# Far-phase projection search: write-out of the found rows moved to the scalar queue, accumulator clearing and PE filler matmuls reworked

A Trainium2 kernel in raw Bass, reviewed for correctness before it was run.

## The reference

~~~python
import numpy as np
import jax
import jax.numpy as jnp
def _softmax(x, axis=-1):
    return jax.nn.softmax(x, axis=axis)
def _gelu(x):
    return jax.nn.gelu(x, approximate=True)
def _silu(x):
    return jax.nn.silu(x)
def _sigmoid(x):
    return jax.nn.sigmoid(x)
def _layernorm(x, axis=-1, eps=1e-05):
    m = jnp.mean(x, axis=axis, keepdims=True)
    v = jnp.var(x, axis=axis, keepdims=True)
    return (x - m) / jnp.sqrt(v + eps)
def _scatter_add(tgt, idx, src, axis=0):
    return tgt.at[idx].add(src)
def _segment_sum(src, seg, n):
    return jax.ops.segment_sum(src, seg, n)
kernel_name = 'mk_gnn_resnorm_d2_gnn_r8_336cfc'
def setup_inputs(seed: int=0):
    np.random.seed(seed)
    _w = jnp.asarray
    def _rec_inputs():
        import jax
        import jax.numpy as jnp
        _gk = jax.random.key(seed)
        x = -0.000202 + 1 * jax.random.normal(jax.random.fold_in(_gk, 1), (12500, 64), jnp.float32)
        src = jax.random.randint(jax.random.fold_in(_gk, 2), (400000,), 0, 12500, jnp.int32)
        dst = jnp.minimum((12500 * jax.random.uniform(jax.random.fold_in(_gk, 3), (400000,)) ** 2.0).astype(jnp.int32), 99999)
        _o = jnp.argsort(dst, stable=True)
        src = src[_o]
        dst = dst[_o]
        edge_attr_64 = -2.25437e-05 + 0.999858 * jax.random.normal(jax.random.fold_in(_gk, 12), (400000, 64), jnp.float32)
        edge_type_32 = jax.random.randint(jax.random.fold_in(_gk, 13), (400000,), 0, 32, jnp.int32)
        return (x, src, dst, edge_attr_64, edge_type_32)
    x, src, dst, edge_attr_64, edge_type_32 = _rec_inputs()
    def _L0_gnn_setup():
        import jax, jax.numpy as jnp
        import numpy as np
        NEG_SLOPE = 0.01
        N, E, D, R = (12500, 125000, 64, 32)
        key = jax.random.key(seed)
        ks = jax.random.split(key, 8)
        return {'nfeat': jax.random.normal(ks[0], (N, D), dtype=jnp.float32), 'efeat': jax.random.normal(ks[1], (E, D), dtype=jnp.float32), 'src': jax.random.randint(ks[2], (E,), 0, N, dtype=jnp.int32), 'dst': jax.random.randint(ks[3], (E,), 0, N, dtype=jnp.int32), 'etype': jax.random.randint(ks[4], (E,), 0, R, dtype=jnp.int32), 'relation_weight': jax.random.normal(ks[5], (R, D, D), dtype=jnp.float32) * 0.05, 'res_w1': jax.random.normal(ks[6], (D, D), dtype=jnp.float32) * 0.05, 'res_w2': jax.random.normal(ks[7], (D, D), dtype=jnp.float32) * 0.05}
    _L0_gnn_all = _L0_gnn_setup()
    _L0_gnn_in = {k: v for k, v in _L0_gnn_all.items() if k in ('relation_weight', 'res_w1', 'res_w2')}
    del _L0_gnn_all
    def _L1_gnn_setup():
        import jax, jax.numpy as jnp
        import numpy as np
        key = jax.random.key(seed)
        k1, k2, k3 = jax.random.split(key, 3)
        N_SRC, N_DST, E, D = (12500, 12500, 200000, 64)
        h = jax.random.normal(k1, (N_SRC, D), dtype=jnp.float32)
        src_idx = jax.random.randint(k2, (E,), 0, N_SRC, dtype=jnp.int32)
        dst_idx = jax.random.randint(k3, (E,), 0, N_DST, dtype=jnp.int32)
        return {'h': h, 'src_idx': src_idx, 'dst_idx': dst_idx, 'num_src': N_SRC, 'num_dst': N_DST}
    _L1_gnn_all = _L1_gnn_setup()
    _L1_gnn_in = {k: v for k, v in _L1_gnn_all.items() if k in ()}
    del _L1_gnn_all
    return {'x': x, 'src': src, 'dst': dst, 'edge_attr_64': edge_attr_64, 'edge_type_32': edge_type_32, 'L0_gnn_relation_weight': _L0_gnn_in['relation_weight'], 'L0_gnn_res_w1': _L0_gnn_in['res_w1'], 'L0_gnn_res_w2': _L0_gnn_in['res_w2']}
def reference(x, src, dst, edge_attr_64, edge_type_32, L0_gnn_relation_weight, L0_gnn_res_w1, L0_gnn_res_w2):
    import jax
    import jax.numpy as jnp
    def _L0_gnn_ref(nfeat, efeat, src, dst, etype, relation_weight, res_w1, res_w2):
        import jax, jax.numpy as jnp
        import numpy as np
        NEG_SLOPE = 0.01
        N, D = nfeat.shape
        h = nfeat
        h_proj = jnp.einsum('nd,rde->rne', h, relation_weight)
        t_r = h_proj[etype, src]
        h_r = h_proj[etype, dst]
        att = jnp.sum(t_r * jnp.tanh(h_r + efeat), axis=-1)
        seg_max = jax.lax.stop_gradient(jax.ops.segment_max(att, dst, num_segments=N))
        att_exp = jnp.exp(att - seg_max[dst])
        denom = jax.ops.segment_sum(att_exp, dst, num_segments=N)
        a = att_exp / denom[dst]
        msg = h[src] * a[:, None]
        h_nb = jax.ops.segment_sum(msg, dst, num_segments=N)
        out = jax.nn.leaky_relu((h + h_nb) @ res_w1.T, NEG_SLOPE) + jax.nn.leaky_relu(h * h_nb @ res_w2.T, NEG_SLOPE)
        return out
    def _L1_gnn_ref(h, src_idx, dst_idx, num_src, num_dst):
        import jax, jax.numpy as jnp
        import numpy as np
        ones = jnp.ones(src_idx.shape[0], dtype=h.dtype)
        out_deg = jnp.clip(jax.ops.segment_sum(ones, src_idx, num_segments=num_src), 1.0)
        in_deg = jnp.clip(jax.ops.segment_sum(ones, dst_idx, num_segments=num_dst), 1.0)
        norm_src = out_deg ** (-1.0)
        norm_dst = in_deg ** (-1.0)
        feat_src = h * norm_src[:, None]
        msgs = feat_src[src_idx]
        rst = jax.ops.segment_sum(msgs, dst_idx, num_segments=num_dst)
        return rst * norm_dst[:, None]
    x = _layernorm(x + _L0_gnn_ref(x, edge_attr_64, src, dst, edge_type_32, L0_gnn_relation_weight, L0_gnn_res_w1, L0_gnn_res_w2), axis=-1)
    x = _layernorm(x + _L1_gnn_ref(x, src, dst, 12500, 12500), axis=-1)
    return x
_drawn_inputs = setup_inputs
def setup_inputs(seed=0):
    import zlib
    import numpy as np
    out = dict(_drawn_inputs(seed))
    spreads = {}
    factors = {}
    for name, (base, spread) in spreads.items():
        noise = np.random.default_rng([zlib.crc32(name.encode()), seed]).standard_normal(out[name].shape)
        drawn = base * np.exp(spread * noise) if base else spread * noise
        out[name] = jnp.asarray(drawn.astype(out[name].dtype))
    for name, factor in factors.items():
        out[name] = (out[name] * factor).astype(out[name].dtype)
    return out
~~~

## The kernel before

This version passed the check below.

Parts that the change does not touch are left out, as marked.

~~~python
import concourse.bass as bass
from concourse import mybir
from contextlib import ExitStack
F32 = mybir.dt.float32
BF16 = mybir.dt.bfloat16
I32 = mybir.dt.int32
U8 = mybir.dt.uint8
ALU = mybir.AluOpType
ACT = mybir.ActivationFunctionType
AX = mybir.AxisListType
P = 128
N, E, D, R = 12500, 400000, 64, 32
T = E // P
G = 25
CHUNKS = T // G
PAIRS = CHUNKS // 2
NB = -(-N // P)
NPAD = NB * P
TAILROWS = N - (NB - 1) * P
GB = 7
GROUPS = NB // GB
PB = 2 * GB
W = D + 1
RW = D + 2
BIG = 1.0e30
EPS = 1.0e-5
SLOPE = 0.01
PAIR_ROWS = R // 2
VECS = 3
KEYS = 4 * R
MT = 5 * G
FAR = 55
TPP = (CHUNKS - FAR) // 5
TILES = P * TPP
WINDOWS = NPAD // 4
STEPS = TILES - 1 + N // 4
K = 15
PER = 6
BLOCKS = PER * FAR
UC = -(-(BLOCKS * K + 1) // P)
KSLOTS, WSLOTS = 4, 3
ALL_TILES = E // MT
PLACES = -(-(ALL_TILES - 1 + N) // P)
LOW = P
ROW = 2 * ((MT + 1) // 2) + MT
QUARTS, UNITS = 2, 16
QU, UU = P // QUARTS, P // UNITS
MADE = "made by the program itself, in these bounds"
assert T * P == E and NB * P >= N and G * CHUNKS == T and GB * GROUPS == NB and GROUPS % 2 == 0
assert PLACES % 2 == 1 and ALL_TILES * MT == E and ALL_TILES % P == 0
assert KEYS == P and BLOCKS * K >= STEPS and FAR % 5 == 0 and FAR % 2 == 1 and PER % 2 == 0 and PER % WSLOTS == 0
def later(count):
    return not (isinstance(count, int) and count == 0)
def in_rows(v, rows, n):
# ... lines 55 to 77 left out
def attention_nodes(nc, sb, ps, sem, res_w1, res_w2, x, xs, ident, iota_row, pool_past, node_end, valid, key, tail,
                    count_s, sums0, yf):
    with ExitStack() as c:
        DEEP = 4
# ... lines 82 to 100 left out
        BANK = 512
# ... lines 102 to 129 left out
        ALL = len(turns)
# ... lines 131 to 133 left out
        with nc.Block() as block:
# ... lines 135 to 153 left out
            def _(dve):
                link = Steps(dve, vstep)
                SETUP = 2
# ... lines 157 to 343 left out
def mean_nodes(nc, sb, ps, sem, xs, iota_row, pool_past, node_end, valid, key, tail, count_d, sums1, out):
    with ExitStack() as c:
# ... lines 346 to 362 left out
        with nc.Block() as block:
# ... lines 364 to 383 left out
            def _(dve):
                link = Steps(dve, vstep)
                SETUP, PER_PAIR = 2, 2 * 8
                def stage(g, s):
                    nc.vector.tensor_copy(idx[:, s, :], node_end[:, bass.ds(g * GB, GB)]).then_inc(staged, 1)
                nc.vector.memset(eps[:, :], EPS).then_inc(eps_ready, 1)
                link.then(nc.vector.tensor_copy(shifted[:, :], key[:, :]))
# ... lines 391 to 453 left out
def neighbour_sums(nc, sb, ps, sem, src, dst, yf, iota_row, ident, upto, ones, pool_past, head_place, key, tail,
                   tile_rows, place_list, sums1):
    with ExitStack() as c:
# ... lines 457 to 481 left out
        TILE_OF = ALL_TILES // P
        HALF_ROW = (MT + 1) // 2
# ... lines 484 to 490 left out
        BANK = 512
        UB = 2
# ... lines 493 to 510 left out
        with nc.Block() as block:
# ... lines 512 to 653 left out
            def _(pe):
# ... lines 655 to 680 left out
                def sums(j, s, h0, h1):
                    if h0 == 0 and (not isinstance(j, int) or j >= 2):
                        pe.wait_ge(run_ready, j - 1)
                    for h in range(h0, h1):
# ... lines 685 to 688 left out
                def share(i):
                    return 0 if i < 1 else -(-NB * i // (UNITS - 1))
                def group(j, s, first=False, final=False):
                    if not final:
                        turn_keys(j + 1, 1 - s)
# ... lines 694 to 700 left out
                pe.wait_ge(rest_ready, 2)
                pe.sem_inc(pe_past, 1)
                group(1, 1)
                group(2, 0)
# ... lines 705 to 711 left out
def gnn_program(nc, x, src, dst, edge_attr, etype, rel_w, res_w1, res_w2, out):
    ctx = ExitStack()
    with ctx:
        def sb(c, name, shape, dt=F32):
            return c.enter_context(nc.sbuf_tensor(name, shape, dt))
        def ps(c, name, shape):
            return c.enter_context(nc.psum_tensor(name, shape, F32))
        def sem(c, name):
            return c.enter_context(nc.semaphore(name))
        early_sems = []
        def early_sem(name):
            early_sems.append(nc.alloc_semaphore(name=name))
            return early_sems[-1]
        table = nc.dram_tensor("table", ((NPAD + 4 * 3) * PAIR_ROWS, VECS * D), F32).ap()
        sums0 = nc.dram_tensor("sums0", (E, RW), F32).ap()
        sums1 = nc.dram_tensor("sums1", (P * PLACES, D), F32).ap()
        tile_rows = nc.dram_tensor("tile_rows", (ALL_TILES, ROW), F32).ap()
        place_list = nc.dram_tensor("place_list", (16 + P * PLACES + 16,), I32).ap()
        table_vec = table.rearrange("a (b d) -> (a b) d", b=VECS)
        tile_keys = nc.dram_tensor("tile_keys", (TILES, MT), F32).ap()
        step_keys = nc.dram_tensor("step_keys", (UC * P, MT), U8).ap()
        cum_list = nc.dram_tensor("cum_list", (16 + UC * P,), I32).ap()
        pe_list = nc.dram_tensor("pe_list", (BLOCKS * 16,), U8).ap()
        sp_list = nc.dram_tensor("sp_list", (BLOCKS * 2,), I32).ap()
        proj_d = nc.dram_tensor("proj_d", (P, TILES + 16, D), F32).ap()
# ... lines 737 to 762 left out
        head_next = sb(lists, "head_next", [P, 1], I32)
        pe_tab = sb(lists, "pe_tab", [1, BLOCKS * 16], U8)
        sp_tab = sb(lists, "sp_tab", [1, BLOCKS * 2], I32)
        src_v, dst_v, type_v = (v.rearrange("(p t) -> p t", p=P) for v in (src, dst, etype))
        def edge_rows(link, c, s, both):
            at = bass.ds(c * G, G)
            at_d = bass.ds(c * G + 1, G)
            nc.vector.tensor_scalar(odd[:, s, :], type_sb[:, at], 1, None, ALU.bitwise_and)
            link.then(nc.vector.tensor_scalar(half[:, :], type_sb[:, at], 1, None, ALU.logical_shift_right))
# ... lines 772 to 781 left out
        with ExitStack() as c1:
            SLOTS = 4
            POOL_DUP, ACT_DUP = 6, 3
            DVE_DUP = PAIR_ROWS - POOL_DUP - ACT_DUP
            FIRST = 4
# ... lines 787 to 793 left out
            QUART = R * D // 4
# ... lines 795 to 799 left out
            LAST, CUT = N - (P - 1) * NB, P - 16
# ... lines 801 to 811 left out
            BLANK = 12 * PAIR_ROWS * VECS * D // P
            LP, LB = BLOCKS // 5, 5
            TILE_OF = T // MT
            SEARCH = 14
            SEARCH_AT = {0: 2, 1: 3, 3: 4}
            NK = TPP * MT
# ... lines 818 to 885 left out
            END = NB // SLOTS
            with nc.Block() as block:
                @block.sync
                def _(sp):
# ... lines 890 to 901 left out
                    def store(b, s, i):
                        sp.wait_ge(dup_ready, b + 1)
                        for k in range(4):
                            sp.wait_ge(taken[k], b + 1)
                        sp.dma_start(table_by_part[:, bass.ds(b, 1), :],
                                     rows[:, s:s + 1, :, :].rearrange("p o r c -> p o (r c)")).then_inc(stored[s], 16)
                    opening(sp, store, False)
                    sp.dma_start(src_sb[:, 0:T], src_v).then_inc(idx_in, 16)
                    with nc.allow_non_contiguous_dma(reason="one number of each partition"):
# ... lines 911 to 923 left out
                    for v, at in enumerate((16, 17, 1)):
                        sp.dma_start(cum_at[:, v, :, :],
                                     cum_list[at:at + BLOCKS * K].rearrange("(p b j) -> p b j", b=LB, j=K)).then_inc(cum_in, 16)
                    part(sp, store, 14, 18)
                    sp.wait_ge(lists_ready, 1)
# ... lines 929 to 932 left out
                    sp.dma_start(pe_tab[:, :], pe_list.unsqueeze(0)).then_inc(lists_in, 16)
                    sp.dma_start(sp_tab[:, :], sp_list.unsqueeze(0)).then_inc(lists_in, 16)
                    part(sp, store, 20, 22)
                    sp.wait_ge(kk_ready, 1)
# ... lines 937 to 945 left out
                def _(pool):
# ... lines 947 to 950 left out
                    def duplicate(b, s, i):
                        if later(b):
                            pool.wait_ge(xbT_ready, b)
                        pool.sem_inc(pool_past, 1)
                        pool.tensor_copy(xb[:, :, :], xs[:, bass.ds(b, 1), :].to_broadcast([P, 2, D])).then_inc(xb_ready, 1)
                        if later(i):
                            pool.wait_ge(stored[s], 16 * i)
                        pool.sem_inc(pool_past, 1)
                        pool.tensor_copy(rows[:, s, PAIR_ROWS - POOL_DUP:PAIR_ROWS, D:2 * D],
                                         xs[:, bass.ds(b, 1), :].to_broadcast([P, POOL_DUP, D])).then_inc(dup_ready, 1)
                    opening(pool, duplicate)
                    pool.iota(tile_no[:, :], [[1, TPP]], base=1, channel_multiplier=TPP,
# ... lines 963 to 972 left out
                    def find(v):
                        q = v // SEARCH
                        if v == 0:
                            pool.wait_ge(last_ready, 1)
                            pool.sem_inc(pool_past, 1)
                            pool.wait_ge(keys_out, 16)
                            pool.sem_inc(pool_past, 1)
                        if q >= 2 and v % SEARCH == 0:
                            pool.wait_ge(searched, q - 1)
                            pool.sem_inc(pool_past, 1)
                        pool.indirect_dma_start(
                            out=found_dst[:, q % 2, v % SEARCH, :], out_offset=None, in_=dst_tiles,
                            in_offset=bass.IndirectOffsetOnAxis(ap=last_i[:, v:v + 1], axis=0)).then_inc(dst_in[q % 2], 16)
                    def step_key(u):
                        if u == 0:
                            pool.wait_ge(cum_ready, 1)
                            pool.sem_inc(pool_past, 1)
                            pool.wait_ge(marks_mm, 1)
                            pool.sem_inc(pool_past, 1)
                        pool.indirect_dma_start(
                            out=kk[:, u, :], out_offset=None, in_=tile_keys,
# ... lines 994 to 1003 left out
                    pool.wait_ge(idx_in, 64)
                    pool.sem_inc(pool_past, 1)
                    pool.indirect_dma_start(
                        out=sample[:, :], out_offset=None, in_=x,
# ... lines 1008 to 1010 left out
                def _(pe):
                    pe.wait_ge(const_done, 1)
                    def transpose_x(b, k):
                        pe.wait_ge(xb_ready, b + 1)
                        pe.sem_inc(pe_past, 1)
                        nc.tensor.transpose(ps_x[k][:, :], xb[:, :, :].rearrange("p a d -> p (a d)"), ident[:, :]).then_inc(xT_ready, 1)
                    def project(b, s, i):
                        if not (isinstance(b, int) and b == NB - 1):
                            transpose_x(b + 1, (s + 1) % 2)
                        pe.wait_ge(xbT_ready, b + 1)
                        if not later(b):
                            pe.wait_ge(w_in, 64)
                        for k in range(4):
                            if later(b):
                                pe.wait_ge(taken[k], b)
                            u, h = k // 2, k % 2
# ... lines 1027 to 1029 left out
                    transpose_x(0, 0)
                    opening(pe, project, False)
                    part(pe, project, 1, 5)
                    pe.wait_ge(hots_ready, 1)
# ... lines 1034 to 1053 left out
                def take_out(engine, copy, k, b, s, i):
                    engine.wait_ge(proj_ready[k], b + 1)
                    if later(i):
                        engine.wait_ge(stored[s], 16 * i)
                    copy(rows[:, s, 4 * k:4 * k + 4, :].rearrange("p q (v e) -> p q v e", e=D)[:, :, 0:VECS:2, :],
                         ps_p[k][:, :].rearrange("p (q v e) -> p q v e", q=4, v=2)).then_inc(taken[k], 1)
                @block.vector
                def _(dve):
# ... lines 1062 to 1070 left out
                    def quarters(b, s, i):
                        take_out(dve, nc.vector.tensor_copy, 0, b, s, i)
                        nc.vector.tensor_copy(rows[:, s, 0:DVE_DUP, D:2 * D],
                                              xs[:, bass.ds(b, 1), :].to_broadcast([P, DVE_DUP, D]))
                        take_out(dve, nc.vector.tensor_copy, 2, b, s, i)
                    opening(dve, quarters)
# ... lines 1077 to 1158 left out
                    PIECE = -(-UC // 4)
# ... lines 1160 to 1183 left out
                def _(act):
# ... lines 1185 to 1189 left out
                    def quarters(b, s, i):
# ... lines 1191 to 1193 left out
                        nc.scalar.copy(rows[:, s, DVE_DUP:DVE_DUP + ACT_DUP, D:2 * D],
                                       xs[:, bass.ds(b, 1), :].to_broadcast([P, ACT_DUP, D]))
                        take_out(act, nc.scalar.copy, 3, b, s, i)
                    take_x(0, 0, 0)
# ... lines 1198 to 1202 left out
        with ExitStack() as c2:
# ... lines 1204 to 1212 left out
            WH = (W + 1) // 2
            BANK = 512
            banks = ps(c2, "banks", [P, 8, BANK])
            hist = banks[:, 0, 0:NB]
            iota_ps, weight = banks[:, 1, 0:P], banks[:, 3, BANK - 32:BANK - 32 + G]
            side = banks[:, 1, P + 32:P + 32 + G].bitcast(I32)
            lane_ps = banks[:, 1, P + 64:P + 65]
            keep = banks[:, 2:4, :].rearrange("p b x -> p (b x)")[:, 0:WH * (1 + G)]
            arg_ps = banks[:, 4:8, :].rearrange("p b x -> p (b x)")[:, 0:G * D].rearrange("p (g d) -> p g d", d=D)
            acc = [banks[:, 4 + 2 * k:6 + 2 * k, :].rearrange("p b x -> p (b x)") for k in range(2)]
            decay = sb(c2, "decay", [P, G])
            add = sb(c2, "add", [P, W, 1 + G])
# ... lines 1225 to 1227 left out
            lo = sb(c2, "lo", [P, G, P], BF16)
            hi = sb(c2, "hi", [P, G, NB], BF16)
            zero = sb(c2, "zero", [P, BANK], BF16)
            after = sb(c2, "after", [P, P])
            wide = sb(c2, "wide", [P, 2, P])
            group = sb(c2, "group", [P, P])
            work = sb(c2, "work", [P, P])
            steps = sb(c2, "steps", [P, 2, P])
            goes_on = sb(c2, "goes_on", [P, 1])
            small = sb(c2, "small", [P, 4])
            win = sb(c2, "win", [P, WSLOTS, K, D])
            keyb = sb(c2, "keyb", [P, KSLOTS, K * MT], U8)
            pick = sb(c2, "pick", [P, WSLOTS, K * MT])
            found = sb(c2, "found", [P, 2, (K + 1) * D])
            ps_in = banks[:, 0, NB:2 * NB]
            ps_wide = banks[:, 0, 2 * NB:2 * NB + 2 * P].rearrange("p (k j) -> p k j", k=2)
            ef_in = [sem(c2, f"ef_in{s}") for s in range(2)]
            gs_in = [sem(c2, f"gs_in{s}") for s in range(2)]
            gd_in = [sem(c2, f"gd_in{s}") for s in range(2)]
            pd_in = [sem(c2, f"pd_in{s}") for s in range(2)]
            stored = [sem(c2, f"rows_stored{s}") for s in range(2)]
            vstep, vstep_near = sem(c2, "vstep"), sem(c2, "vstep_near")
            tanh_arg, tanh_done = sem(c2, "tanh_arg"), sem(c2, "tanh_done")
            exp_arg, decay_done = sem(c2, "exp_arg"), sem(c2, "decay_done")
            keep_ready, run_ready, rows_ready = sem(c2, "keep_ready"), sem(c2, "run_ready"), sem(c2, "rows_ready")
            onehot_ready, onehot_used = sem(c2, "onehot_ready"), sem(c2, "onehot_used")
            hist_done, init_done = sem(c2, "hist_done"), sem(c2, "init_done")
            counted, count_mm, pstep = sem(c2, "counted"), sem(c2, "count_mm"), sem(c2, "pstep")
            tail_ready, tail_mm = sem(c2, "tail_ready"), sem(c2, "tail_mm")
            ex_arg, ex_done = sem(c2, "exarg_t"), sem(c2, "exdone_t")
            gs_rest = sem(c2, "gs_rest")
            win_in = [sem(c2, f"win_in{k}") for k in range(WSLOTS)]
            key_in = [sem(c2, f"key_in{k}") for k in range(KSLOTS)]
            spare_ready, prod_done, att_done = sem(c2, "spare_ready"), sem(c2, "prod_done"), sem(c2, "att_done")
            ef_taken = sem(c2, "ef_taken")
            pick_ready, found_mm, found_ready, found_out = sem(c2, "pick_ready"), sem(c2, "found_mm"), sem(c2, "found_ready"), sem(c2, "found_out")
            sp_past = sem(c2, "sp_past")
            EARLY = 16
            LAST = ((0, EARLY), (EARLY, G))
            edges = edge_attr.rearrange("(p t) d -> p t d", p=P)
            sums0_v = sums0.rearrange("(p t) w -> p t w", p=P)
            windows = table.rearrange("(w a) c -> a w c", a=4 * PAIR_ROWS)
            step_list = step_keys.rearrange("u e -> (u e)")
            proj_v = proj_d[:, 0:TILES, :].rearrange("e (p k) d -> p k e d", k=TPP)
            with nc.Block() as block:
                @block.sync
                def _(sp):
                    def load(c, s):
                        sp.dma_start(ef[:, s, :, :], edges[:, bass.ds(c * G, G), :]).then_inc(ef_in[s], 16)
                    def inputs(b, k):
                        g0 = nc.values_load(sp_tab[0:1, bass.ds(2 * b, 1)], engines=[mybir.EngineType.SP],
                                            min_val=0, max_val=N // 4 - 1, skip_runtime_bounds_check_because=MADE)
                        if not isinstance(b, int) or b >= WSLOTS:
                            sp.wait_ge(found_mm, b - WSLOTS + 1)
                            sp.sem_inc(sp_past, 1)
                        for h in range(2):
                            sp.dma_start(win[64 * h:64 * h + 64, k, :, :],
                                         windows[:, bass.ds(g0, K), 2 * h * D:(2 * h + 1) * D]).then_inc(win_in[k], 16)
                    def keys(b, slot):
                        sp.dma_start(keyb[:, slot, :],
                                     step_list[bass.ds((b * K + 1) * MT, K * MT)].unsqueeze(0).to_broadcast([P, K * MT])).then_inc(key_in[slot], 16)
                    def outputs(b, k):
                        i0 = nc.values_load(sp_tab[0:1, bass.ds(2 * b + 1, 1)], engines=[mybir.EngineType.SP],
                                            min_val=0, max_val=TILES - 1, skip_runtime_bounds_check_because=MADE)
                        sp.wait_ge(found_ready, b + 1)
                        sp.sem_inc(sp_past, 1)
                        if later(b):
                            sp.wait_ge(found_out, 16 * b)
                        sp.sem_inc(sp_past, 1)
                        sp.dma_start(proj_d[:, bass.ds(i0, K + 1), :],
                                     found[:, k, :].rearrange("p (i d) -> p i d", d=D)).then_inc(found_out, 16)
                    def far(c, s):
                        for j in range(PER):
                            b = PER * c + j
                            if j >= 2 or later(c):
                                sp.wait_ge(pick_ready, b - 1)
                                sp.sem_inc(sp_past, 1)
                            keys(b + 2, (PER * s + j + 2) % KSLOTS)
                            inputs(b, j % WSLOTS)
                            if j >= 2 or later(c):
                                outputs(PER * c + j - 2, j % 2)
                            if j == 3:
                                sp.wait_ge(tanh_arg, c + 1)
                                sp.sem_inc(sp_past, 1)
                                load(c + 2, s)
                    def projected(c, s, k, c5):
                        sp.wait_ge(slot_ready, c + 1)
                        sp.sem_inc(sp_past, 1)
                        sp.dma_start(gd[:, s, :, :], proj_v[:, bass.ds(k, 1), G * c5:G * c5 + G, :].rearrange("p o e d -> p (o e) d")).then_inc(pd_in[s], 16)
                    load(0, 0)
                    load(1, 1)
                    keys(0, 0)
                    keys(1, 1)
                    far(0, 0)
                    with sp.Fori(0, (FAR - 1) // 2) as i:
                        far(2 * i + 1, 1)
                        far(2 * i + 2, 0)
                    outputs(BLOCKS - 2, 0)
                    outputs(BLOCKS - 1, 1)
                    sp.wait_ge(found_out, 16 * BLOCKS)
                    for k in range(KSLOTS):
                        sp.wait_ge(key_in[k], 16 * len(range(k, BLOCKS + 2, KSLOTS)))
                    def near(n, m):
                        c, s = FAR + 10 * n + m, (m + 1) % 2
                        if not isinstance(c, int) or c >= FAR + 2:
                            sp.wait_ge(tanh_arg, c - 1)
                            sp.sem_inc(sp_past, 1)
                            load(c, s)
                        projected(c, s, 2 * n + m // 5, m % 5)
                    for m in range(10):
                        near(0, m)
                    with sp.Fori(1, (CHUNKS - FAR) // 10) as n:
                        for m in range(10):
                            near(n, m)
                @block.gpsimd
                def _(pool):
                    def gather(c, s, both, early=G):
                        pool.wait_ge(slot_ready, c + 1)
                        pool.sem_inc(pool_past, 1)
                        for g in range(G):
                            pool.indirect_dma_start(
# ... lines 1349 to 1357 left out
                    gather(FAR - 1, 0, True)
                    gather(FAR, 1, False)
                    with pool.Fori(FAR // 2 + 1, PAIRS) as i:
                        gather(2 * i, 0, False)
                        gather(2 * i + 1, 1, False)
                    gather(CHUNKS - 1, 0, False, early=EARLY)
                @block.vector
                def _(dve):
                    link_far, link_near, plan = Steps(dve, vstep), Steps(dve, vstep_near), Steps(dve, pstep)
                    SETUP, FAR_STEPS, NEAR_STEPS = 4, 12, 11
                    nc.vector.memset(found[:, 1, 0:D], 0.0)
                    nc.vector.memset(zero[:, :], 0.0).then_inc(init_done, 1)
                    nc.vector.tensor_copy(iota_ps, iota_row[:, 0:P])
                    nc.vector.tensor_scalar(lane_ps, iota_col[:, 0:1], 1.0, None, ALU.add)
# ... lines 1372 to 1374 left out
                    def low_hots(c, link):
                        if later(c):
                            dve.wait_ge(onehot_ready, c)
                        at = bass.ds(c * G, G)
                        nc.vector.tensor_scalar(digit[:, 0, :], src_sb[:, at], P - 1, None, ALU.bitwise_and)
                        link.then(nc.vector.tensor_scalar(digit[:, 1, :], src_sb[:, at], 7, None, ALU.logical_shift_right))
                        if later(c):
                            dve.wait_ge(onehot_used, c)
                        nc.vector.tensor_tensor(lo[:, :, :], iota_ps[:, 0:P].unsqueeze(1).to_broadcast([P, G, P]),
# ... lines 1384 to 1391 left out
                    def picks(c, s, i, j):
                        b, k, at = PER * c + j, j % WSLOTS, PER * s + j
                        dve.wait_ge(key_in[at % KSLOTS], 16 * (2 * PER // KSLOTS * i + at // KSLOTS + 1))
                        if j >= WSLOTS or later(c):
                            dve.wait_ge(found_mm, b - WSLOTS + 1)
                        nc.vector.tensor_tensor(pick[:, k, :], keyb[:, at % KSLOTS, :], lane_ps.to_broadcast([P, K * MT]),
                                                ALU.is_equal).then_inc(pick_ready, 1)
                    def front(c, s, i, link, far=False):
                        if far:
                            picks(c, s, i, 0)
                        at = bass.ds(c * G, G)
                        at_d = bass.ds(c * G + 1, G)
                        nc.vector.tensor_copy(side, odd[:, s, :])
                        link.then(nc.vector.tensor_tensor(same[:, :], dst_sb[:, at_d], dst_sb[:, at], ALU.is_equal))
                        link.then(nc.vector.tensor_scalar(gap[:, :], same[:, :], -1.0, BIG, ALU.add, ALU.mult))
                        if far:
                            picks(c, s, i, 1)
                    def back(c, s, i, link, far=False, t0=0, t1=G, before=G):
                        n, k = t1 - t0, c + (1 if t0 else 0)
                        arg_t, att_t = gd[:, s, t0:t1, :] if far else arg_ps[:, t0:t1, :], att[:, t0:t1]
# ... lines 1412 to 1434 left out
                        nc.vector.tensor_tensor(prod[:, t0:t1, :], arg_t, vec[:, :, 0, :], ALU.mult).then_inc(prod_done, 1)
                        if later(k):
                            dve.wait_ge(rows_ready, k)
                        if not t0:
# ... lines 1439 to 1521 left out
                    with dve.Fori(FAR // 2 + 1, PAIRS - 1) as i:
                        near_chunk(2 * i, 0, i)
                        near_chunk(2 * i + 1, 1, i)
                    near_chunk(CHUNKS - 3, 0, PAIRS - 1)
                    link_near.at((CHUNKS - 2 - FAR) * NEAR_STEPS)
                    front(CHUNKS - 2, 1, PAIRS - 1, link_near)
                    back(CHUNKS - 2, 1, PAIRS - 1, link_near)
                    counts()
                    front(CHUNKS - 1, 0, PAIRS, link_near)
                    for t0, t1 in LAST:
                        back(CHUNKS - 1, 0, PAIRS, link_near, False, t0, t1, before=t0 or G)
                    tails()
                @block.scalar
                def _(act):
                    def take_found(b, k):
                        act.wait_ge(found_mm, b + 1)
                        if later(b) and later(b - 1):
                            act.wait_ge(found_out, 16 * (b - 1))
                        nc.scalar.copy(found[:, k, :], acc[k]).then_inc(found_ready, 1)
                    def take_ef(c, s, i, t0=0, t1=G):
                        act.wait_ge(ef_in[s], 16 * (i + 1))
                        act.wait_ge(prod_done, c + (1 if t0 else 0))
                        nc.scalar.copy(arg_ps[:, t0:t1, :], ef[:, s, t0:t1, :]).then_inc(ef_taken, 1)
                    def chunk(c, s, i, far=False, t0=0, t1=G, follows=None):
                        n, k = t1 - t0, c + (1 if t0 else 0)
                        arg_t = gd[:, s, t0:t1, :] if far else arg_ps[:, t0:t1, :]
                        run_t, keep_t = in_rows(run, W, n), in_rows(keep, WH, n)
                        if far:
                            if later(c):
                                take_found(PER * c - 1, 1)
                            take_found(PER * c, 0)
                        if t0:
                            act.wait_ge(gs_rest, 16 * n)
                        else:
                            act.wait_ge(gs_in[s], 16 * (G * i + t1))
                        if later(k):
                            act.wait_ge(att_done, k)
                        nc.scalar.copy(prod[:, t0:t1, :], gs[:, s, t0:t1, D:2 * D]).then_inc(spare_ready, 1)
                        act.wait_ge(tanh_arg, k + 1)
                        nc.scalar.activation(arg_t, arg_t, ACT.Tanh).then_inc(tanh_done, 1)
                        if far:
                            take_found(PER * c + 1, 1)
                        act.wait_ge(exp_arg, k + 1)
                        nc.scalar.activation(weight[:, t0:t1], ex_in[:, 0, t0:t1], ACT.Exp)
                        nc.scalar.activation(decay[:, t0:t1], ex_in[:, 1, t0:t1], ACT.Exp).then_inc(decay_done, 1)
                        act.wait_ge(decay_done, k + 1)
                        if n < G:
                            nc.scalar.copy(keep_t[:, :, 0], zero[:, 0:WH])
                        nc.scalar.copy(keep_t[:, :, 1:],
                                       decay[:, t0:t1].unsqueeze(1).to_broadcast([P, WH, n])).then_inc(keep_ready, 1)
                        if far:
                            take_found(PER * c + 2, 0)
                        if follows:
                            take_ef(*follows)
                        act.wait_ge(run_ready, k + 1)
                        if later(i):
                            act.wait_ge(stored[s], 16 * i)
                        nc.scalar.copy(rowbuf[:, s, t0:t1, 0:W], run_t[:, :, 1:].rearrange("p w t -> p t w"))
                        nc.scalar.copy(rowbuf[:, s, t0:t1, W], mx[:, 1 + t0:1 + t1]).then_inc(rows_ready, 1)
                        act.wait_ge(rows_ready, k + 1)
                        act.dma_start(sums0_v[:, bass.ds(c * G + t0, n), :], rowbuf[:, s, t0:t1, :]).then_inc(stored[s], 16)
                        if far:
                            take_found(PER * c + 3, 1)
                            take_found(PER * c + 4, 0)
                    chunk(0, 0, 0, True)
                    chunk(1, 1, 0, True)
# ... lines 1588 to 1590 left out
                    chunk(FAR - 1, 0, FAR // 2, True)
                    take_found(BLOCKS - 1, 1)
                    act.wait_ge(found_ready, BLOCKS)
                    take_ef(FAR, 1, FAR // 2)
                    chunk(FAR, 1, FAR // 2, follows=(FAR + 1, 0, FAR // 2 + 1))
# ... lines 1596 to 1598 left out
                    for t0, t1 in LAST:
                        chunk(CHUNKS - 1, 0, PAIRS, False, t0, t1)
                    act.wait_ge(ex_arg, 1)
                    nc.scalar.activation(small[:, 1:2], small[:, 3:4], ACT.Exp).then_inc(ex_done, 1)
# ... lines 1603 to 1605 left out
                def _(pe):
                    pe.wait_ge(init_done, 1)
                    nc.tensor.matmul(hist, zero[:, 0:P], zero[:, 0:NB], start=True, stop=False)
                    def histogram(c):
                        pe.wait_ge(onehot_ready, c + 1)
                        for g in range(G):
                            last = nc.tensor.matmul(hist, lo[:, g, :], hi[:, g, :], start=False, stop=False)
                        last.then_inc(onehot_used, 1)
                    def walk(c, j):
                        b, k, w = PER * c + j, j % 2, j % WSLOTS
                        _, slots = nc.values_load_multi_w_load_instructions(
                            pe_tab[0:1, bass.ds(16 * b, 16)], engines=[mybir.EngineType.PE], min_val=0, max_val=K,
                            skip_runtime_bounds_check_because=MADE)
                        if j >= 2 or later(c):
                            pe.wait_ge(found_ready, b - 1)
                        for h in range(2):
                            nc.tensor.matmul(acc[k][:, h * BANK:(h + 1) * BANK], zero[:, 0:P], zero[:, :], start=True, stop=False)
                        pe.wait_ge(win_in[w], 32 * (PER // WSLOTS * c + j // WSLOTS + 1))
                        pe.wait_ge(pick_ready, b + 1)
                        for t in range(K):
                            at_w = nc.s_assert_within(slots[0] - slots[t] + t, 0, K - 1, skip_runtime_bounds_check_because=MADE) if t else 0
                            nc.tensor.matmul(acc[k][0:MT, bass.ds(slots[t] * D, D)], pick[:, w, t * MT:(t + 1) * MT],
                                             win[:, w, bass.ds(at_w, 1), :].rearrange("p o d -> p (o d)"), start=False, stop=False)
                        nc.tensor.matmul(acc[k][:, BANK:BANK + D], zero[:, 0:P], zero[:, 0:D], start=False, stop=True)
                        if j or later(c):
                            pe.wait_ge(found_ready, b)
                        nc.tensor.matmul(acc[k][:, 0:D], ident[:, :], found[:, 1 - k, bass.ds(slots[K] * D, D)],
                                         start=False, stop=True).then_inc(found_mm, 1)
                    histogram(0)
                    for j in range(PER):
                        walk(0, j)
                    with pe.Fori(1, FAR) as c:
                        histogram(c)
                        for j in range(PER):
                            walk(c, j)
                    with pe.Fori(FAR, CHUNKS) as c:
                        histogram(c)
                    nc.tensor.matmul(hist, zero[:, 0:P], zero[:, 0:NB], start=False, stop=True).then_inc(hist_done, 1)
                    pe.wait_ge(counted, 1)
                    nc.tensor.matmul(ps_in, steps[:, 0, :], ends[:, 1:], start=True, stop=False)
                    nc.tensor.matmul(ps_in, steps[:, 1, :], ends[:, 0:NB], start=False, stop=True).then_inc(count_mm, 1)
                    pe.wait_ge(tail_ready, 1)
                    nc.tensor.matmul(ps_wide[:, 0, :], wide[:, 0, :], ident[:, :], start=True, stop=True)
                    nc.tensor.matmul(ps_wide[:, 1, :], wide[:, 1, :], ident[:, :], start=True, stop=True).then_inc(tail_mm, 1)
# ... lines 1650 to 1657 left out
_INS = ['x', 'src', 'dst', 'edge_attr_64', 'edge_type_32', 'L0_gnn_relation_weight', 'L0_gnn_res_w1', 'L0_gnn_res_w2']
_OUTS = [((N, D), 'float32')]
def kernel(**inputs):
    import numpy as _np
    import concourse.bacc as _bacc
    from concourse import mybir as _mybir
    from concourse.bass_utils import run_bass_kernel_spmd as _run
    nc = _bacc.Bacc("TRN2", target_bir_lowering=False, num_devices=1)
    arrays, args = {}, []
    for name in _INS:
        a = _np.ascontiguousarray(inputs[name])
        arrays[f"in_{name}_dram"] = a
        args.append(nc.dram_tensor(f"in_{name}_dram", a.shape, _mybir.dt.from_np(a.dtype), kind="ExternalInput").ap())
    for i, (shape, dtype) in enumerate(_OUTS):
        dt = _mybir.dt.from_np(_np.dtype(dtype))
        args.append(nc.dram_tensor(f"out_{i}_dram", shape, dt, kind="ExternalOutput").ap())
# ... lines 1674 to 1677 left out
~~~

## The change

The write of each block's found rows to `proj_d` moves from the sync queue into `take_found` on the scalar engine, directly behind the copy that produces the rows. Each block now opens its two accumulator banks with a 64-column zero matmul instead of a 512-column one, relying on the bank-wide clearing of the written-bits, and all four banks are zeroed once at the start. A zero matmul into an unused part of bank 0 follows every search step to keep the tensor engine busy.

~~~diff
--- before.py
+++ after.py
@@ -1239,8 +1239,9 @@
             keyb = sb(c2, "keyb", [P, KSLOTS, K * MT], U8)
             pick = sb(c2, "pick", [P, WSLOTS, K * MT])
             found = sb(c2, "found", [P, 2, (K + 1) * D])
             ps_in = banks[:, 0, NB:2 * NB]
+            fill = banks[:, 0, 2 * NB:2 * NB + 2 * P]
             ps_wide = banks[:, 0, 2 * NB:2 * NB + 2 * P].rearrange("p (k j) -> p k j", k=2)
             ef_in = [sem(c2, f"ef_in{s}") for s in range(2)]
             gs_in = [sem(c2, f"gs_in{s}") for s in range(2)]
             gd_in = [sem(c2, f"gd_in{s}") for s in range(2)]
@@ -1260,9 +1261,9 @@
             key_in = [sem(c2, f"key_in{k}") for k in range(KSLOTS)]
             spare_ready, prod_done, att_done = sem(c2, "spare_ready"), sem(c2, "prod_done"), sem(c2, "att_done")
             ef_taken = sem(c2, "ef_taken")
             pick_ready, found_mm, found_ready, found_out = sem(c2, "pick_ready"), sem(c2, "found_mm"), sem(c2, "found_ready"), sem(c2, "found_out")
-            sp_past = sem(c2, "sp_past")
+            sp_past, act_past = sem(c2, "sp_past"), sem(c2, "act_past")
             EARLY = 16
             LAST = ((0, EARLY), (EARLY, G))
             edges = edge_attr.rearrange("(p t) d -> p t d", p=P)
             sums0_v = sums0.rearrange("(p t) w -> p t w", p=P)
@@ -1285,28 +1286,16 @@
                                          windows[:, bass.ds(g0, K), 2 * h * D:(2 * h + 1) * D]).then_inc(win_in[k], 16)
                     def keys(b, slot):
                         sp.dma_start(keyb[:, slot, :],
                                      step_list[bass.ds((b * K + 1) * MT, K * MT)].unsqueeze(0).to_broadcast([P, K * MT])).then_inc(key_in[slot], 16)
-                    def outputs(b, k):
-                        i0 = nc.values_load(sp_tab[0:1, bass.ds(2 * b + 1, 1)], engines=[mybir.EngineType.SP],
-                                            min_val=0, max_val=TILES - 1, skip_runtime_bounds_check_because=MADE)
-                        sp.wait_ge(found_ready, b + 1)
-                        sp.sem_inc(sp_past, 1)
-                        if later(b):
-                            sp.wait_ge(found_out, 16 * b)
-                        sp.sem_inc(sp_past, 1)
-                        sp.dma_start(proj_d[:, bass.ds(i0, K + 1), :],
-                                     found[:, k, :].rearrange("p (i d) -> p i d", d=D)).then_inc(found_out, 16)
                     def far(c, s):
                         for j in range(PER):
                             b = PER * c + j
                             if j >= 2 or later(c):
                                 sp.wait_ge(pick_ready, b - 1)
                                 sp.sem_inc(sp_past, 1)
                             keys(b + 2, (PER * s + j + 2) % KSLOTS)
                             inputs(b, j % WSLOTS)
-                            if j >= 2 or later(c):
-                                outputs(PER * c + j - 2, j % 2)
                             if j == 3:
                                 sp.wait_ge(tanh_arg, c + 1)
                                 sp.sem_inc(sp_past, 1)
                                 load(c + 2, s)
@@ -1321,10 +1310,8 @@
                     far(0, 0)
                     with sp.Fori(0, (FAR - 1) // 2) as i:
                         far(2 * i + 1, 1)
                         far(2 * i + 2, 0)
-                    outputs(BLOCKS - 2, 0)
-                    outputs(BLOCKS - 1, 1)
                     sp.wait_ge(found_out, 16 * BLOCKS)
                     for k in range(KSLOTS):
                         sp.wait_ge(key_in[k], 16 * len(range(k, BLOCKS + 2, KSLOTS)))
                     def near(n, m):
@@ -1533,12 +1520,21 @@
                     tails()
                 @block.scalar
                 def _(act):
                     def take_found(b, k):
+                        i0 = nc.values_load(sp_tab[0:1, bass.ds(2 * b + 1, 1)], engines=[mybir.EngineType.Activation],
+                                            min_val=0, max_val=TILES - 1, skip_runtime_bounds_check_because=MADE)
                         act.wait_ge(found_mm, b + 1)
                         if later(b) and later(b - 1):
                             act.wait_ge(found_out, 16 * (b - 1))
                         nc.scalar.copy(found[:, k, :], acc[k]).then_inc(found_ready, 1)
+                        act.wait_ge(found_ready, b + 1)
+                        act.sem_inc(act_past, 1)
+                        if later(b):
+                            act.wait_ge(found_out, 16 * b)
+                            act.sem_inc(act_past, 1)
+                        act.dma_start(proj_d[:, bass.ds(i0, K + 1), :],
+                                      found[:, k, :].rearrange("p (i d) -> p i d", d=D)).then_inc(found_out, 16)
                     def take_ef(c, s, i, t0=0, t1=G):
                         act.wait_ge(ef_in[s], 16 * (i + 1))
                         act.wait_ge(prod_done, c + (1 if t0 else 0))
                         nc.scalar.copy(arg_ps[:, t0:t1, :], ef[:, s, t0:t1, :]).then_inc(ef_taken, 1)
@@ -1618,20 +1614,24 @@
                             skip_runtime_bounds_check_because=MADE)
                         if j >= 2 or later(c):
                             pe.wait_ge(found_ready, b - 1)
                         for h in range(2):
-                            nc.tensor.matmul(acc[k][:, h * BANK:(h + 1) * BANK], zero[:, 0:P], zero[:, :], start=True, stop=False)
+                            nc.tensor.matmul(acc[k][:, h * BANK:h * BANK + D], zero[:, 0:P], zero[:, 0:D], start=True, stop=False)
                         pe.wait_ge(win_in[w], 32 * (PER // WSLOTS * c + j // WSLOTS + 1))
                         pe.wait_ge(pick_ready, b + 1)
                         for t in range(K):
                             at_w = nc.s_assert_within(slots[0] - slots[t] + t, 0, K - 1, skip_runtime_bounds_check_because=MADE) if t else 0
                             nc.tensor.matmul(acc[k][0:MT, bass.ds(slots[t] * D, D)], pick[:, w, t * MT:(t + 1) * MT],
                                              win[:, w, bass.ds(at_w, 1), :].rearrange("p o d -> p (o d)"), start=False, stop=False)
+                            nc.tensor.matmul(fill, zero[:, 0:P], zero[:, 0:2 * P], start=False, stop=False)
                         nc.tensor.matmul(acc[k][:, BANK:BANK + D], zero[:, 0:P], zero[:, 0:D], start=False, stop=True)
                         if j or later(c):
                             pe.wait_ge(found_ready, b)
                         nc.tensor.matmul(acc[k][:, 0:D], ident[:, :], found[:, 1 - k, bass.ds(slots[K] * D, D)],
                                          start=False, stop=True).then_inc(found_mm, 1)
+                    for k in range(2):
+                        for h in range(2):
+                            nc.tensor.matmul(acc[k][:, h * BANK:(h + 1) * BANK], zero[:, 0:P], zero[:, :], start=True, stop=True)
                     histogram(0)
                     for j in range(PER):
                         walk(0, j)
                     with pe.Fori(1, FAR) as c:
~~~

## The check

The check is the build for the chip, then a run in the instruction-level simulator with its race detector on. The run must end, and the outputs must be finite and agree with the reference within bounds. The ways it can end:

A. it passes
B. a data race: two accesses to the same memory (SBUF, PSUM or DRAM) that nothing orders, a PSUM bank conflict among them
C. a semaphore race: a wait that different increments can meet, or an increment or clear that is not ordered with a wait and can change what the wait sees
D. deadlock or hang: instructions wait on each other for ever, whether the build finds the cycle, the simulator stops, or the run times out
E. NaN or inf turns up in an output or on the way
F. wrong values: finite, but they differ from the reference by more than the check allows
G. a read of memory that was never written or still holds another tile's data, or an access out of bounds
H. the build refuses the kernel: no space, an operand or instruction that the hardware rules do not allow, or a check of the builder such as low-precision accumulation
I. the chip stops the program with an error

## The review, before the run

Constants: NB=98, TPP=14, TILES=1792, STEPS=4916, BLOCKS=330 (4950 step places), MT=125, 16 slots of 64 columns over two banks per `acc[k]`.

**Narrow clear of `acc` (least trusted).** The opening matmul now writes only `acc[k][:, h * BANK:h * BANK + D]`, which is slots 0 and 8.
- The Trainium skill's PSUM page says a start matmul clears the bits of the whole 2 KiB bank on the quadrants it writes. M=128 covers all four quadrants. The first step to reach any other slot therefore overwrites and later steps add.
- If only the written columns were cleared, slots 1–7 and 9–15 would add onto block b-2, giving wrong values.
- `take_found` copies all 1024 columns, including slots not reached in this block. These hold old finite data, because the new loop before `histogram(0)` writes every column of banks 4–7.
- Reading data whose bits were cleared is already done in the passing version: `ps_wide[:, 1, :]` starts in the same bank after `ps_wide[:, 0, :]`.
- Rows 125–127 are not written by the 125-row step matmuls, so they stay zero.

**Does stale data reach a result?**
- `at_w` implies slots rise by at most one per step, so slots from `slots[0]` (0 or 1) to the last are all written. Slot 0 always gets zero plus the carry.
- The carry reads `slots[K]`, the last tile of the previous block, which was visited.
- Unreached slots go to `proj_d` above the last tile. Later blocks start at that tile and overwrite them in order. The tail past TILES fits in `TILES + 16` and `proj_v` never reads it.
- `projected` reads only e < 125.

**`proj_d` writes.** DMA b follows `act.wait_ge(found_out, 16 * b)`, so one is in flight at a time. Overlapping 16-tile ranges are ordered and no two DMAs share the semaphore's count. The total is 330·16=5280, matching SP's `sp.wait_ge(found_out, 16 * BLOCKS)` before `projected`.

**`found`.** The copy is ordered before the DMA by `act.wait_ge(found_ready, b + 1)`. The copy of b overwrites what DMA b-2 read, and `found_out >= 16 * (b - 1)` covers that. PE's carry read of b-2 in walk b-1 is covered by `found_mm >= b + 1`. At b=1 there is no earlier DMA from that half, and skipping the wait is right.

**`acc` reuse.** PE waits `found_ready >= b - 1` before reopening half k, so the copy of b-2 is done. `arg_ps` shares these banks but is first written after `act.wait_ge(found_ready, BLOCKS)`.

**Hang.** SP lost its waits on `found_ready` and kept those on `pick_ready`, `found_mm` and `tanh_arg`. ACT's new waits are on its own copy and its own earlier DMA. No new cycle appears. Key slots (b+2 reuses b-2 after `pick_ready >= b - 1`) and window slots (`found_mm >= b - 2`) never depended on the removed code.

**`fill`.** Columns 196–451 of bank 0 lie clear of `hist` (0–97) and `ps_in` (98–195). It uses `start=False`, so the histogram's bits survive. Only zeros are written. Bank 0 was already PE-only until `hist_done`, so there is no new bank conflict. `ps_wide` reuses those columns later on the same engine with `start=True`.

**`sp_tab` on ACT.** It was loaded in the previous block. SP and PE read their tables in this block without a further wait, so the block boundary should also order ACT. The wait on `lists_in` is in omitted lines, a small uncertainty. Index 2b+1 reaches 659 of 660.

**Build.** The dynamic DMA keeps its SP form, ACT is a hardware-DGE queue by the skill's DMA page, and ACT makes 12 register loads per two chunks where SP made 24. `act_past` is one more semaphore and nothing waits on it. `zero[:, 0:2 * P]` fits its 512 columns.

**Numerics.** Sums are unchanged; an overwrite replaces adding to zero.

Chances: A 87%, B 3%, C 1%, D 2%, E 1%, F 3%, G 1%, H 2%, I 0%.
Forecast: A.

## The result

The version passed the check. It also gave the right result on a Trainium2 chip.

## Which parts matter

Each of these was run through the same check:

- the change without its part at lines 1541 to 1622 (from `def take_ef(c, s, i, t0=0, t1=G):`) of the kernel before: deadlocked ("DeadlockException: Deadlock detected! / simulate(): machine quiescent with 12 timeline(s) still parked — deadlock: /   core 0 I-21697: parked on SemWait { wait: SyncWait { sync_type: semaphore, id: 146, ant_name: Some("found_ready"), wait_mode: sem_ge_imm, wait_value: Some(3), wait_reg: None }, receive_overhead_ns: 12 }")
- the change without its part at lines 1629 to 1634 (from `nc.tensor.matmul(acc[k][:, BANK:BANK + D], zero[:, 0:P], zero[:, 0:D],`) of the kernel before: read memory that it had not written, or went out of bounds ("RuntimeError: Attempt to read data for psum tensor banks (id: 9) accessed memory that's potentially conflicting with /   - ps_p2 (line 718, ")

## Why

**The opening matmul covers 64 columns per bank.** `nc.tensor.matmul(acc[k][:, h * BANK:h * BANK + D], zero[:, 0:P], zero[:, 0:D], start=True, stop=False)` writes slots 0 and 8 only. It still clears the written-bits of each whole bank, on all four quadrants because M is 128. The first step into any slot but 0 and 8 therefore overwrites, and later steps add; in slots 0 and 8 every step adds onto the opening's zeros. Had the clear reached only the written columns, walk b would have added onto the sums of walk b-2 in the same half. The right results in the simulator and on the chip argue against that.

**Columns that a block does not reach.** `nc.scalar.copy(found[:, k, :], acc[k]).then_inc(found_ready, 1)` reads all 1024 columns. The old 512-column opening wrote them all for every block; the new one does not. The loop before `histogram(0)` supplies one full write of banks 4 to 7.

The run without lines 1629 to 1634 dropped this loop and the `fill` matmul. It stopped on a read of `banks` that could still conflict with `ps_p2`, a tensor of the earlier phase. The missing loop fits that. The `fill` columns are not read by any shown line before `ps_wide` is written there. The message does not name the reading instruction, so the link to `take_found` is an inference.

**Stale finite data after that.** Unreached slots hold an older block's values or zeros and go to `proj_d` above the block's last tile. Later blocks rewrite those of these tiles that lie below `TILES`, and `act.wait_ge(found_out, 16 * b)` keeps the writes in order. Without that wait, successive 16-tile ranges could overlap in flight (not run).

**The moved DMA.** Its increments are what `take_found` itself waits for. The run without lines 1541 to 1622 dropped the DMA and restored the wide opening, while SP's `outputs` stayed removed. Counting it out:
- `take_found(0, 0)` and `take_found(1, 1)` need no `found_out`.
- `take_found(2, 0)` waits `found_out >= 16`, which nothing raises, so `found_ready` stays at 2.
- In `walk(0, 3)`, PE passes `pe.wait_ge(found_ready, b - 1)` at 2. It then parks before the carry at `pe.wait_ge(found_ready, b)`, which needs 3, the value in the message.

So by this count ACT can never reach its copy for block 2, and PE waits behind it. With the DMA in place there are 330 increments of 16. SP's `sp.wait_ge(found_out, 16 * BLOCKS)` then passes at 5280.

**`found` between copy and DMA.** The copy and the DMA start on one engine, so `act.wait_ge(found_ready, b + 1)` is what makes the copied data complete before the DMA reads it. Leaving it out would race (not run). The next copy into the same half waits for `found_out >= 16 * (b - 1)`.

**`fill` in bank 0.** It uses `start=False` on columns 196 to 451. The histogram accumulates in columns 0 to 97 of that bank. A `start=True` there would have cleared the histogram's bits in mid-count, and later histogram matmuls would have overwritten instead of added (not run).

**Not settled.** No run left out the narrow opening alone or `fill` alone. Whether `fill` or the narrow opening saves time is not shown.

## On a chip

The simulator's pass leaves open whether silicon also clears a whole bank's written-bits from a 64-column start matmul. The PSUM page of the Trainium skill reports that measured on trn2, as the whole 2 KiB bank on the quadrants written, and the reported chip run gave the right result. Nothing shown measures the speed of the change on the chip.

## The review in hindsight

The forecast was right. The deciding step was to separate the clearing of bits from the presence of data: "These hold old finite data, because the new loop before `histogram(0)` writes every column of banks 4–7." The run without that loop and without `fill` stopped on a PSUM read of bytes tied to an earlier tensor, which fits the loop being needed to pass the check.

The account of the DMA is also consistent with the runs: with it removed, the simulator reported a wait for `found_ready` at 3, which fits `take_found` starving on `found_out` and PE parking behind it.

One step was looser than stated: "`at_w` implies slots rise by at most one per step". The bound `0` to `K - 1` on `slots[0] - slots[t] + t` limits only the total rise since step 0, and its runtime check is skipped. It does not by itself exclude a skipped slot, which, slot 8 apart, would now keep stale data inside the valid range. That property belongs to the code that makes the lists; the passing result is consistent with it.

## What to carry to other kernels

When an initialising matmul is narrowed, check two things apart: which written-bits it still clears, and which columns a later full-width copy reads that nothing now writes. On trn2 a start matmul clears the bits of the whole bank on its quadrants but leaves the data outside its own output, so a single full write beforehand may be needed. When a DMA moves to another queue, recount every wait on its semaphore, including those in the routine that now issues it.
